# A change to a kernel

A Trainium2 kernel in raw Bass. Each change is traced through the code before it is run; then its result is given, and at the end why.

## The inputs

The reference program's inputs, by name, type and shape:

~~~text
x: float32 [8, 512, 256]
condB_tauraws: float32 [8]
cond_256: float32 [8, 64]
condB_bn2: float32 [8]
cond_1024: float32 [8, 256]
itok_B_0_2: int32 [8]
L0_cond_tau_ctx: float32 []
L0_cond_Wg: float32 [256, 512]
L0_cond_bg: float32 [256]
L0_cond_Wn1: float32 [64, 256]
L0_cond_bn1: float32 [64]
L0_cond_Wsoma: float32 [256, 256]
L0_cond_bsoma: float32 [256]
L0_cond_Wtemp: float32 [256, 256]
L0_cond_btemp: float32 [256]
L0_cond_Wout: float32 [256, 256]
L0_cond_gamma: float32 [256]
L0_cond_beta: float32 [256]
L1_cond_expert_wi: float32 [4, 256, 1024]
L1_cond_expert_wo: float32 [4, 1024, 256]
L1_cond_share_wi: float32 [3, 256, 1024]
L1_cond_share_wo: float32 [3, 1024, 256]
L1_cond_gate_vecs: float32 [3, 4]
L1_cond_gate_w1: float32 [1024, 256]
L1_cond_gate_w2: float32 [256, 4]
~~~

## The kernel

This version passes the check below. Parts that the changes do not touch are left out, as marked.

~~~python
from contextlib import ExitStack
import numpy as np
import concourse.bass as bass
from concourse import mybir
ALU = mybir.AluOpType
ACT = mybir.ActivationFunctionType
F32 = mybir.dt.float32
F32R = mybir.dt.float32r
I32 = mybir.dt.int32
AX_X = mybir.AxisListType.X
P = 128
B, T, E = 8, 512, 256
CT = E // P
D = 8
# ... lines 15 to 28 left out
NU = 4
TT = T // P
LN_EPS = 1e-5
W_N1, W_N2, W_GATE, W_SUM, W_SOMA, W_TEMP, W_OUT, W_ALL = np.cumsum(
    [0, CT * P, P, CT * E, CT * E, CT * E, CT * E, CT * E]).tolist()
W_PARTS = (slice(0, W_GATE), slice(W_GATE, W_SOMA), slice(W_SOMA, W_TEMP), slice(W_TEMP, W_ALL))
# ... lines 35 to 99 left out
HALF = T // 2
# ... lines 101 to 130 left out
def build(nc, x, w_ctx, params, types_row, types_all, shared_wi, shared_wo, expert_wi, expert_wo,
# ... lines 132 to 136 left out
    with ExitStack() as ctx:
        def sb(name, shape, dt=F32):
            return ctx.enter_context(nc.sbuf_tensor(name, shape, dt))
        def sem(name):
            return ctx.enter_context(nc.semaphore(name))
        def sems(name, n):
            return [sem(f"{name}{i}") for i in range(n)]
# ... lines 144 to 150 left out
        wc_hi = sb("wc_hi", [P, W_ALL], F32R)
        wc_lo = sb("wc_lo", [P, W_ALL], F32R)
# ... lines 153 to 162 left out
        alpha = sb("alpha", [P, D + 1])
# ... lines 164 to 181 left out
        normed = sb("normed", [P, TT, E])
# ... lines 183 to 186 left out
        gpart = sb("gpart", [P, E])
        gw2 = sb("gw2", [P, 4, E])
# ... lines 189 to 198 left out
        rstd = sb("rstd", [P, TT])
        eps = sb("eps", [P, 1])
        warmth = sb("warmth", [P, 1])
        ps_up = [ctx.enter_context(nc.psum_tensor(f"ps_up{i}", [P, T], F32)) for i in range(NU)]
        ps_down = [ctx.enter_context(nc.psum_tensor(f"ps_down{i}", [P, T], F32)) for i in range(CT)]
        ps_aux = [ctx.enter_context(nc.psum_tensor(f"ps_aux{i}", [P, T], F32)) for i in range(2)]
        par_loaded = sem("par_loaded")
        types_loaded = sem("types_loaded")
        wc_loaded = sems("wc_loaded", len(W_PARTS))
        ident_loaded = sem("ident_loaded")
        consts_ready = sem("consts_ready")
        consts_chain = sem("consts_chain")
        ones_ready = sem("ones_ready")
        alpha_exp = sem("alpha_exp")
        blend_ready = sem("blend_ready")
        wc_hi_ready = sem("wc_hi_ready")
        wc_ready = sems("wc_ready", len(W_PARTS))
        wi_loaded = sems("wi_loaded", 2)
        wo_loaded = sems("wo_loaded", 2)
        wi_landed = sems("wi_landed", 2)
        wo_landed = sems("wo_landed", 2)
        wi_kept = sems("wi_kept", 2)
        wo_kept = sems("wo_kept", 2)
        ex_loaded = sems("ex_loaded", 2)
        ex_hi_ready = sem("ex_hi_ready")
        ex_lo_ready = sem("ex_lo_ready")
        ex_kept = sems("ex_kept", 2)
# ... lines 226 to 235 left out
        aux_ready = sems("aux_ready", 2)
        aux_free = sems("aux_free", 2)
        x_loaded = sems("x_loaded", 2)
# ... lines 239 to 246 left out
        modb_loaded = sems("modb_loaded", 2)
# ... lines 248 to 279 left out
        last_stored = sems("last_stored", 2)
# ... lines 281 to 284 left out
        final_mixed = sems("final_mixed", 2)
        again_loaded = sems("again_loaded", 2)
# ... lines 287 to 302 left out
        open_modb_loaded = sems("open_modb_loaded", D - TURNED)
# ... lines 304 to 307 left out
        open_weights = sem("open_weights")
# ... lines 309 to 336 left out
        select = gpart[0:D, 0:OPEN_SPREAD * P].rearrange("d (s p) -> d s p", s=OPEN_SPREAD)
        raw_wc = y[:, :, :, :].rearrange("p i c t -> p (i c t)")
# ... lines 339 to 341 left out
        modt = gw2[:, 0, 0:TT * D].rearrange("p (t d) -> p t d", t=TT)
        scaled = [modb[:, i, :, :].rearrange("p d t -> p (d t)").rearrange("p (t e) -> p t e", t=TT) for i in range(2)]
        gpart_hi, gpart_lo = ct_hi[:, 0, 0:E], ct_lo[:, 0, 0:E]
        mod = normed[0:D, 0:T // E, :].rearrange("p t e -> p (t e)")
        open_mod_half = normed[0:D, T // E:2 * T // E, :].rearrange("p t e -> p (t e)")
# ... lines 347 to 354 left out
        turned = temporal[:, :, :].rearrange("p c (t a j) -> p a c t j", t=TT, a=4)
        def x_of(n):
            return xt[n % 2][:, :, :]
        def quarter(i):
            return slice(i * P // 4, (i + 1) * P // 4)
        def raw_part(i):
# ... lines 361 to 366 stand in the diff
            def run(b, parity, p, last, ending=None):
                for k in range(LAST_SLOTS if last else SLOTS):
                    if k == SLOTS:
                        p = ending
                    for s in p.steps(eng, k):
                        beside(s, k, p)
# ... lines 373 to 385 left out
        def slot_of(k, last):
# ... lines 387 to 389 left out
            return k, slice(0, T)
        again_wi = [(xg_hi, xg_lo), (ct_hi[:, :, :], ct_lo[:, :, :])]
        again_wo = [(wc_hi[:, 0:UT * E], wc_lo[:, 0:UT * E]),
# ... lines 393 to 401 left out
        def _(sp):
# ... lines 403 to 466 left out
            def load_x(m):
                if m > 1:
                    sp.wait_ge(x2_ready, (m - 1) * 2)
                sp.dma_start(x_of(m).rearrange("p c t -> p (c t)"), x[m]).then_inc(x_loaded[m % 2], 16)
# ... lines 471 to 494 left out
            def beside(step, k, p):
# ... lines 496 to 501 left out
                elif step.startswith("modb"):
# ... lines 503 to 505 left out
                    if q >= 2:
                        sp.wait_ge(ema_in, (n - 1) * (2 * D) + 4 * (q - 1))
# ... lines 508 to 513 left out
                elif step == "store1":
                    for c in range(CT):
                        sp.wait_ge(final_mixed[1], (NS + 1) * CT + c + 1)
                        sp.dma_start(out[f].rearrange("p (c t) -> p c t", c=CT)[:, c, half(1)], x2[:, p.f_parity, c, half(1)])\
                            .then_inc(last_stored[1], 16)
                elif step == "store":
                    sp.wait_ge(mixed, f * 8 + 8)
# ... lines 521 to 530 stand in the diff
            load_raw_wo(0)
            load_raw_wi(1)
            load_x(1)
            sp.dma_start(raw_part(3), w_ctx[0][:, W_PARTS[3]]).then_inc(wc_loaded[3], 16)
            load_raw_wo(1)
            sp.wait_ge(open_mod_ready, 1)
            sp.dma_start(open_mod_scratch, open_mod_half).then_inc(open_mod_stored, 16)
            sp.wait_ge(open_mod_stored, 16)
            for d in range(TURNED, D):
# ... lines 540 to 552 left out
        def _(pe):
# ... lines 554 to 557 left out
            def up_rest(ps, w_hi, parity, tokens):
                for c in range(CT):
                    mm = pe.matmul(ps, w_hi[c], x2_lo[:, parity, c, tokens], start=False, stop=c == CT - 1)
                return mm
            def up(b, at, parity, tokens=None, done=True, last=False):
# ... lines 563 to 590 left out
                mm = up_rest(ps, [weights(c)[0] for c in range(CT)], parity, tokens)
                if done:
                    mm.then_inc(up_done, 1)
            def down(b, at, last=False):
# ... lines 595 to 604 left out
                for c in range(CT):
# ... lines 606 to 619 left out
                    if SLOTS <= at < AGAIN:
                        bank = ps_aux[1][:, c * HALF:(c + 1) * HALF]
# ... lines 622 to 626 left out
                for bank, w, stop in banks:
                    mm = pe.matmul(bank, w, hid_lo[:, at % NU, tokens], start=False, stop=stop)
                mm.then_inc(down_done, 1)
# ... lines 630 to 637 left out
            def modulation(ps):
                at = slice(W_N2, W_N2 + P)
                pe.matmul(ps, wc_hi[:, at], modh_hi[:, :], start=True, stop=False)
                return pe.matmul(ps, wc_hi[:, at], modh_lo[:, :], start=False, stop=True)
            def project(p, stage, terms):
                for m in range(CT):
                    if later(p.aux[m][stage]):
                        pe.wait_ge(aux_free[m], p.aux[m][stage])
                    for i, (w, xh, xl) in enumerate(terms):
                        at = slice(w + m * P, w + (m + 1) * P)
# ... lines 648 to 655 stand in the diff
            def beside(step, k, p):
                n, f = p.n, p.f
                x_terms = lambda w: [(w + c * E, xg_hi[:, c, :], xg_lo[:, c, :]) for c in range(CT)]
                c_terms = lambda w: [(w + c * E, ct_hi[:, c, :], ct_lo[:, c, :]) for c in range(CT)]
                if step == "soma":
                    project(p, "soma", x_terms(W_SOMA))
                elif step == "mod_hidden":
# ... lines 663 to 665 left out
                    for c in range(CT):
                        at = slice(W_N1 + c * P, W_N1 + (c + 1) * P)
                        mm = product(ps_aux[0][:, :], wc_hi[:, at], wc_lo[:, at], xg_hi[:, c, :], xg_lo[:, c, :],
                                     c == 0, c == CT - 1)
                    mm.then_inc(aux_ready[0], 1)
                elif step == "mod":
                    if n == 1:
                        pe.wait_ge(open_soma1, CT)
                    pe.wait_ge(modh_split, n)
                    if n == 1:
                        pe.wait_ge(wc_ready[0], 1)
                    if later(p.aux[1]["mod"]):
                        pe.wait_ge(aux_free[1], p.aux[1]["mod"])
# ... lines 679 to 684 stand in the diff
                        gate_product(ps_aux[m], m, xh, xl, edge).then_inc(aux_ready[m], 1)
                elif step == "tgate":
                    if n == 1:
                        pe.wait_ge(wc_ready[3], 1)
                    pe.wait_ge(temp_hi_ready, n)
                    at = [[slice(W_TEMP + c * E + m * P, W_TEMP + c * E + (m + 1) * P) for c in range(CT)] for m in range(CT)]
                    for m in range(CT):
                        if later(p.aux[m]["tgate"]):
                            pe.wait_ge(aux_free[m], p.aux[m]["tgate"])
                        for c in range(CT):
                            pe.matmul(ps_aux[m][:, :], wc_hi[:, at[m][c]], ct_hi[:, c, :], start=c == 0, stop=False)
                            pe.matmul(ps_aux[m][:, :], wc_lo[:, at[m][c]], ct_hi[:, c, :], start=False, stop=False)
                    pe.wait_ge(temp_split, n)
                    for m in range(CT):
                        for c in range(CT):
                            mm = pe.matmul(ps_aux[m][:, :], wc_hi[:, at[m][c]], ct_lo[:, c, :], start=False, stop=c == CT - 1)
                        mm.then_inc(aux_ready[m], 1)
                elif step == "out":
                    pe.wait_ge(sg_hi_ready, n)
                    places = [(t, c, slice(t * P, (t + 1) * P), slice(W_OUT + c * E, W_OUT + (c + 1) * E))
                              for t in range(TT) for c in range(CT)]
                    for t, c, tok, at in places:
                        if t % 2 == 0 and c == 0 and later(p.aux[t // 2]["out"]):
                            pe.wait_ge(aux_free[t // 2], p.aux[t // 2]["out"])
                        place = ps_aux[t // 2][:, (t % 2) * E:(t % 2 + 1) * E]
                        pe.matmul(place, xg_hi[:, c, tok], wc_hi[:, at], start=t % 2 == 0 and c == 0, stop=False)
                        pe.matmul(place, xg_hi[:, c, tok], wc_lo[:, at], start=False, stop=False)
                    pe.wait_ge(sg_split, n)
                    for t, c, tok, at in places:
                        mm = pe.matmul(ps_aux[t // 2][:, (t % 2) * E:(t % 2 + 1) * E], xg_lo[:, c, tok], wc_hi[:, at],
                                       start=False, stop=t % 2 == 1 and c == CT - 1)
                        if t % 2 == 1 and c == CT - 1:
                            mm.then_inc(aux_ready[t // 2], 1)
                elif step == "turn":
                    pe.wait_ge(normed_ready, n)
                    for c in range(CT):
                        if later(p.aux[c]["turn"]):
                            pe.wait_ge(aux_free[c], p.aux[c]["turn"])
                        for t in range(TT):
                            mm = pe.transpose(ps_aux[c][:, t * P:(t + 1) * P], normed[:, t, c * P:(c + 1) * P], ident[:, :])
                        mm.then_inc(aux_ready[c], 1)
                elif step == "gate_hidden":
                    if later(p.aux[0]["gate_hidden"]):
                        pe.wait_ge(aux_free[0], p.aux[0]["gate_hidden"])
                    if final(f):
                        pe.wait_ge(gate_part, f * 8 + 8)
                        pe.matmul(ps_aux[0][:, 0:E], ones[:, :], gpart[:, :], start=True, stop=True).then_inc(aux_ready[0], 1)
# ... lines 732 to 743 left out
            def next_x_terms(bank, w, m):
# ... lines 745 to 750 left out
                for c in range(CT):
                    mm = context(bank[:, :], w + c * stride, x1_hi[:, c, :], x1_lo[:, c, :], c == 0, c == CT - 1, m)
# ... lines 753 to 762 left out
            def open_somas(m, tiles=range(CT)):
                for c in tiles:
                    mm = context(ps_down[m][:, :], W_SOMA + c * E, xg_hi[:, c, :], xg_lo[:, c, :], c == 0, c == CT - 1, m)
                if c == CT - 1:
                    mm.then_inc(open_soma, 1)
            def gates_back(c):
                pe.wait_ge(open_pre, CT)
                pe.wait_ge(gated_ready, c + 1)
                for t in range(TT):
                    mm = pe.transpose(ps_aux[t // 2][:, (t % 2) * E + c * P:(t % 2) * E + (c + 1) * P],
                                      gates[:, c, t * P:(t + 1) * P], ident[:, :])
                mm.then_inc(open_gates_back, 1)
            def turn_in(d):
# ... lines 776 to 780 left out
                for t in range(TT):
                    pe.wait_ge(open_scaled, i * TT + t + 1)
                    for c in range(CT):
                        mm = pe.transpose(ps_up[(d + 1) % 2 * CT + c][:, t * P:(t + 1) * P], scaled[i % 2][:, t, c * P:(c + 1) * P],
                                          ident[:, :])
                mm.then_inc(open_turned_in, 1)
            def open_gate(h):
                for c in range(CT):
                    pe.wait_ge(open_total, h * CT + c + 1)
                    for m in range(CT):
                        mm = pe.matmul((ps_aux, ps_up)[h][m][:, half(h)], late_wc[:, c * E + m * P:c * E + (m + 1) * P],
                                       open_total_of[:, c, half(h)], start=c == 0, stop=c == CT - 1)
                        if c == CT - 1:
                            mm.then_inc(open_tgate, 1)
            def open_project(h):
                for c in range(CT):
                    pe.wait_ge(open_sg, h * CT + c + 1)
                    for t in range(2):
                        mm = pe.matmul(ps_up[2 + h][:, t * E:(t + 1) * E], gates[:, c, (2 * h + t) * P:(2 * h + t + 1) * P],
                                       late_wc[:, CT * E + c * E:CT * E + (c + 1) * E], start=c == 0 and t == 0,
                                       stop=c == CT - 1 and t == 1)
                mm.then_inc(open_out, 1)
            def open_turn_back(h):
                bank = (ps_down[0], ps_up[2])[h]
                pe.wait_ge(open_total, 2 * CT)
                for t in range(2):
                    pe.wait_ge(open_normed, 2 * h + t + 1)
                    for c in range(CT):
                        mm = pe.transpose(bank[:, c * HALF + t * P:c * HALF + (t + 1) * P],
                                          normed[:, 2 * h + t, c * P:(c + 1) * P], ident[:, :])
                mm.then_inc(open_turn, 1)
            def opening():
                pe.wait_ge(ones_ready, 1)
                fill("x")
                pe.wait_ge(wc_loaded[0], 16)
                pe.wait_ge(x_loaded[0], 16)
                for c in range(CT):
# ... lines 818 to 826 stand in the diff
                pe.matmul(ps_up[1][:, :], raw_wc[0:H1, W_N2:W_N2 + P], modh[0:H1, :], start=True, stop=True).then_inc(open_mod, 1)
                pe.wait_ge(x_ready, 1)
                pe.wait_ge(wc_ready[1], 1)
                gate_product(ps_aux[1], 1, xg_hi_all, xg_lo_all).then_inc(open_wgate, 1)
                pe.wait_ge(open_select, OPEN_SPREAD)
                pe.wait_ge(mod_ready, 1)
# ... lines 833 to 835 left out
                for t in range(TT):
                    mm = pe.matmul(ps_up[1][:, t * D:(t + 1) * D], mod[:, t * P:(t + 1) * P], ident[0:D, 0:D], start=True,
                                   stop=True)
                mm.then_inc(open_modt_sum, 1)
                pe.wait_ge(wc_ready[2], 1)
# ... lines 841 to 853 left out
                pe.wait_ge(wc_loaded[3], 16)
# ... lines 855 to 858 left out
                next_x_terms(ps_aux[0], W_SOMA, 0).then_inc(open_x1_done, 1)
# ... lines 860 to 867 left out
                next_x_terms(ps_aux[1], W_SOMA, 1).then_inc(open_x1_done, 1)
# ... lines 869 to 873 left out
        def _(act):
            def hi(out_ap, in_ap):
                return act.activation(out_ap, in_ap, ACT.Copy)
            def both(t):
                return t[:, :, :]
            def wi_round(u):
# ... lines 880 to 884 left out
                hi(wi_hi[:, u % 2, :], raw_wi[:, u % 2, :]).then_inc(wi_hi_ready, 1)
            def wo_round(u):
# ... lines 887 to 891 left out
                hi(wo_hi[:, u % 2, :], raw_wo[:, u % 2, :]).then_inc(wo_hi_ready, 1)
            def late_weights_round():
                act.wait_ge(wc_loaded[3], 16)
                hi(wc_hi[:, W_PARTS[3]], late_wc).then_inc(wc_hi_ready, 1)
            def tile_round(j):
                act.wait_ge(ex_loaded[j % 2], 16 * (j // 2 + 1))
                if j == 1:
                    act.wait_ge(wc_ready[3], 1)
                hi(ex[:, j % 2, 0, :].bitcast(F32R), ex[:, j % 2, 1, :]).then_inc(ex_hi_ready, 1)
# ... lines 901 to 933 left out
            def beside(step, k, p):
                n, f = p.n, p.f
                if step == "next_x_hi":
                    act.wait_ge(x_loaded[(n + 1) % 2], ((n + 1) // 2 + 1) * 16)
                    hi(both(xg_hi), both(x_of(n + 1))).then_inc(x_hi_ready, 1)
# ... lines 939 to 943 left out
                elif step == "mod_hidden":
                    act.wait_ge(aux_ready[0], p.aux[0]["mod_hidden"] + 1)
                    act.activation(modh[:, :], ps_aux[0][:, :], ACT.Gelu, bias=col(C_BN1)).then_inc(aux_free[0], 1)
                    act.wait_ge(aux_free[0], p.aux[0]["mod_hidden"] + 1)
                    hi(modh_hi[:, :], modh[:, :]).then_inc(modh_hi_ready, 1)
# ... lines 949 to 963 left out
                elif step == "temp_hi":
                    act.wait_ge(ema_sum, (n - 1) * (2 * D) + 2 * D)
                    hi(both(ct_hi), both(temporal)).then_inc(temp_hi_ready, 1)
                elif step == "sg_hi":
                    act.wait_ge(sg_ready, (n - 1) * 2 + 2)
                    hi(both(xg_hi), both(gates)).then_inc(sg_hi_ready, 1)
# ... lines 970 to 979 left out
                elif step == "base":
                    act.wait_ge(gated_ready, n * CT + CT)
                    for c in range(CT):
                        act.activation(x_of(n)[:, c, :], x_of(n)[:, c, :], ACT.Identity, bias=col(C_BETA, c)).then_inc(base_ready, 1)
# ... lines 984 to 986 left out
                elif step == "x2_hi":
                    act.wait_ge(x2_ready, n * 2 + 2)
                    hi(both(x2_hi[:, p.n_parity, :, :]), both(x2[:, p.n_parity, :, :])).then_inc(x2_hi_ready, 1)
                elif step == "gate_part_hi":
                    act.wait_ge(gate_part, f * 8 + 8)
                    hi(gpart_hi, gpart[:, :]).then_inc(gate_part_hi_ready, 1)
# ... lines 993 to 999 left out
            def opening():
                act.wait_ge(par_loaded, 16)
                act.activation(alpha[:, :], par[:, C_TAU:C_TAU + D + 1], ACT.Exp).then_inc(alpha_exp, 1)
                act.wait_ge(consts_ready, 1)
                for c in range(CT):
                    act.activation(blend_w[:, c, :], par[:, C_BLEND + c * D:C_BLEND + (c + 1) * D], ACT.Exp,
                                   bias=soft[:, c:c + 1], accum_out=soft[:, 2 + c:3 + c]).then_inc(alpha_exp, 1)
                for t in range(TYPES):
                    act.activation(pairs[:, t, :], par[:, C_GV + t * NE:C_GV + (t + 1) * NE], ACT.Exp,
                                   bias=soft[:, 4 + t:5 + t], scale=10.0, accum_out=soft[:, 7 + t:8 + t])\
                        .then_inc(alpha_exp, 1)
                fetch_table(ACT.Gelu)
                act.wait_ge(x_loaded[0], 16)
                hi(both(xg_hi), both(x_of(0))).then_inc(x_hi_ready, 1)
# ... lines 1014 to 1021 stand in the diff
                fetch_table(ACT.Sigmoid)
                act.wait_ge(wc_loaded[2], 16)
                hi(wc_hi[:, W_PARTS[2]], raw_wc[:, W_PARTS[2]]).then_inc(wc_hi_ready, 1)
                def diagonals(d):
                    for c in range(CT):
                        at = d * CT + c
# ... lines 1028 to 1032 left out
                act.activation(mod[:, :], ps_up[1][0:D, :], ACT.Sigmoid, bias=par[0:D, C_BN2:C_BN2 + 1]).then_inc(mod_ready, 1)
# ... lines 1034 to 1044 left out
                def next_x_round():
                    act.wait_ge(x_loaded[1], 16)
                    hi(both(x1_hi), both(x_of(1))).then_inc(open_x1_hi, 1)
                def scale_gates(d):
# ... lines 1049 to 1053 left out
                    for t in range(TT):
                        act.activation(scaled[i % 2][:, t, :], ps_aux[t // 2][:, (t % 2) * E:(t % 2 + 1) * E], ACT.Copy,
# ... lines 1056 to 1074 left out
                def base(c):
                    act.activation(x2[:, 0, c, :], x_of(0)[:, c, :], ACT.Identity, bias=col(C_BETA, c)).then_inc(open_base, 1)
# ... lines 1077 to 1085 left out
                def x2_round(h):
                    for c in range(CT):
                        act.wait_ge((open_resid, x2_ready)[c], h + 1)
                        hi(x2_hi[:, 0, c, half(h)], x2[:, 0, c, half(h)]).then_inc(open_x2_hi, 1)
# ... lines 1090 to 1104 left out
                hi(modh_hi[:, :], modh[:, :]).then_inc(modh_hi_ready, 1)
                for c in range(CT):
                    act.wait_ge(open_x1_done, (1, 3)[c])
                    act.activation(soma[:, c, :], ps_aux[c][:, :], ACT.Gelu, bias=col(C_BSOMA, c)).then_inc(open_soma1, 1)
# ... lines 1109 to 1113 left out
        def _(dve):
            def lo(out_ap, in_ap, hi_ap):
                return dve.tensor_tensor(out_ap, in_ap, f32(hi_ap), ALU.subtract)
# ... lines 1117 to 1123 left out
            def wi_rest(u):
                dve.wait_ge(wi_hi_ready, u + 1)
                lo(wi_lo[:, u % 2, :], raw_wi[:, u % 2, :], wi_hi[:, u % 2, :]).then_inc(wi_ready, 1)
            def wo_rest(u):
                dve.wait_ge(wo_hi_ready, u + 1)
                lo(wo_lo[:, u % 2, :], raw_wo[:, u % 2, :], wo_hi[:, u % 2, :]).then_inc(wo_ready, 1)
            def tile_rest(j):
                dve.wait_ge(ex_hi_ready, j + 1)
                lo(ex[:, j % 2, 1, :].bitcast(F32R), ex[:, j % 2, 1, :], ex[:, j % 2, 0, :]).then_inc(ex_lo_ready, 1)
            def add_expert_b(b, tokens, done, tiles=range(CT)):
                dve.wait_ge(down_done, b * SLOTS + SLOTS)
                dve.wait_ge(y_ready, b * 8 + 8)
                for c in tiles:
                    dve.scalar_tensor_tensor(y[:, 0, c, tokens], ps_down[c][:, tokens], wa_now[:, 1:2], y[:, 0, c, tokens],
                                             ALU.mult, ALU.add).then_inc(done, 1)
# ... lines 1139 to 1169 left out
            def mix(f, parity, i):
# ... lines 1171 to 1173 left out
                for c in range(CT):
                    if at:
                        dve.wait_ge(mixed, f * 8 + (2 * at - 1 + c))
                    dve.scalar_tensor_tensor(x2[:, parity, c, :], y[:, y_at(i, parity), c, :], g[:, i:i + 1], x2[:, parity, c, :],
                                             ALU.mult, ALU.add).then_inc(mixed, 1)
            def final_add(h, at, parity, part, scale, tiles=range(CT)):
                for c in tiles:
                    if at:
                        dve.wait_ge(final_mixed[h], 2 * at - 1 + c)
                    dve.scalar_tensor_tensor(x2[:, parity, c, half(h)], part(c), scale, x2[:, parity, c, half(h)],
                                             ALU.mult, ALU.add).then_inc(final_mixed[h], 1)
            def final_part(step, parity):
                if step == "final_scale":
                    dve.wait_ge(gate_soft, (B - 1) * 6 + 6)
                    dve.tensor_scalar(final_w[:, :], wa_now[:, :], g[:, 0:1], None, ALU.mult).then_inc(final_scale, 1)
# ... lines 1189 to 1208 left out
            def ema_scan(n, d, c):
                dve.wait_ge(ema_in, (n - 1) * (2 * D) + (2 * d + 1 + c))
# ... lines 1211 to 1213 left out
            def beside(step, k, p):
                n, f = p.n, p.f
                if step == "next_x_lo":
                    dve.wait_ge(x_hi_ready, n + 1)
                    lo(both(xg_lo), both(x_of(n + 1)), both(xg_hi)).then_inc(x_ready, 1)
                elif step == "wgate_scan":
                    for c in range(CT):
                        dve.wait_ge(aux_ready[c], p.aux[c]["wgate"] + 1)
                        gate_scan(c).then_inc(aux_free[c], 1)
                        if n == 1 and c == 0:
                            dve.wait_ge(wc_hi_ready, 5)
                            lo(wc_lo[:, W_PARTS[3]], late_wc, wc_hi[:, W_PARTS[3]]).then_inc(wc_ready[3], 1)
                elif step == "mod_hidden_lo":
                    dve.wait_ge(modh_hi_ready, n)
                    lo(modh_lo[:, :], modh[:, :], modh_hi[:, :]).then_inc(modh_split, 1)
                elif step == "gated":
                    for c in range(CT):
                        dve.wait_ge(wgate_ready, (n - 1) * 2 + c + 1)
                        dve.tensor_tensor(gates[:, c, :], gates[:, c, :], x_of(n)[:, c, :], ALU.mult).then_inc(gated_ready, 1)
                elif step.startswith("ema_in"):
# ... lines 1234 to 1238 left out
                    for c in range(CT):
                        if d:
                            dve.wait_ge(ema_sum, (n - 1) * (2 * D) + (2 * d - 1 + c))
                        dve.scalar_tensor_tensor(trace_of(d)[:, c, :], modb[:, d // 2 % 2, d % 2, :], blend_w[:, c, d:d + 1],
                                                 gates[:, c, :], ALU.mult, ALU.mult).then_inc(ema_in, 1)
                    ema_scan(n, d, 0)
                elif step.startswith("ema_out"):
                    d = int(step[-1])
                    ema_scan(n, d, 1)
                    if d:
                        for c in range(CT):
                            dve.wait_ge(ema_trace, (n - 1) * (2 * D - 2) + (2 * d - 1 + c))
                            dve.tensor_tensor(temporal[:, c, :], trace[:, c, :], temporal[:, c, :], ALU.add).then_inc(ema_sum, 1)
                elif step == "temp_lo":
                    dve.wait_ge(temp_hi_ready, n)
                    lo(both(ct_lo), both(temporal), both(ct_hi)).then_inc(temp_split, 1)
                elif step == "sg":
                    for c in range(CT):
                        dve.wait_ge(aux_free[c], p.aux[c]["tgate"] + 1)
                        dve.tensor_tensor(gates[:, c, :], gates[:, c, :], soma[:, c, :], ALU.mult).then_inc(sg_ready, 1)
                elif step == "sg_lo":
                    dve.wait_ge(sg_hi_ready, n)
                    lo(both(xg_lo), both(gates), both(xg_hi)).then_inc(sg_split, 1)
                elif step == "ln_stats":
                    for t in range(TT):
                        dve.wait_ge(aux_ready[t // 2], p.aux[t // 2]["out"] + 1)
                        dve.bn_stats(stats[:, t, :], ps_aux[t // 2][:, (t % 2) * E:(t % 2 + 1) * E]).then_inc(stats_ready, 1)
# ... lines 1266 to 1288 left out
                elif step == "residual":
# ... lines 1290 to 1292 left out
                    for c in range(CT):
                        dve.scalar_tensor_tensor(x2[:, p.n_parity, c, :], temporal[:, c, :], col(C_GAMMA, c), x_of(n)[:, c, :],
                                                 ALU.mult, ALU.add).then_inc(x2_ready, 1)
# ... lines 1296 to 1304 left out
                elif step == "gate_part":
# ... lines 1306 to 1308 left out
                    for i, q in ((6, 0), (7, 1)):
                        dve.wait_ge(gate_part, f * 8 + i)
                        dve.scalar_tensor_tensor(gpart[:, :], gw1[:, q, :], y[:, 0, q, 0:1], gpart[:, :], ALU.mult,
                                                 ALU.add).then_inc(gate_part, 1)
                elif step == "gate_part_lo":
                    dve.wait_ge(gate_part, f * 8 + 8)
                    dve.wait_ge(gate_part_hi_ready, f + 1)
                    lo(gpart_lo, gpart[:, :], gpart_hi).then_inc(gate_part_split, 1)
# ... lines 1317 to 1326 left out
                elif step == "gate_soft":
                    dve.wait_ge(gate_sig, f + 1)
                    dve.tensor_scalar(gexp[:, :], gsig[:, :], -1.0, 1.0, ALU.mult, ALU.add).then_inc(gate_soft, 1)
# ... lines 1330 to 1332 left out
                    dve.tensor_tensor(gexp[:, :], gexp[:, :], gsig[:, :], ALU.mult).then_inc(gate_soft, 1)
                    dve.wait_ge(gate_soft, f * 6 + 3)
                    dve.tensor_reduce(gsum[:, :], gexp[:, :], AX_X, ALU.add).then_inc(gate_soft, 1)
# ... lines 1336 to 1338 left out
                    dve.tensor_scalar(g[:, :], gexp[:, :], grec[:, :], None, ALU.mult).then_inc(gate_soft, 1)
# ... lines 1340 to 1397 left out
            def open_gated(c):
                dve.wait_ge(open_wsig, c + 1)
                dve.tensor_tensor(gates[:, c, :], gates[:, c, :], x_of(0)[:, c, :], ALU.mult).then_inc(gated_ready, 1)
            def open_input(d, c):
# ... lines 1402 to 1404 left out
                dve.scalar_tensor_tensor(open_traces[d % len(open_traces)][:, c, :], modulation, 0.5, gates[:, c, :],
                                         ALU.add, ALU.mult).then_inc(open_in_dve, 1)
            def open_scan(d, c, tokens=slice(0, T)):
# ... lines 1408 to 1421 left out
                dve.tensor_tensor_scan(buf[:, c, tokens], alpha[:, d:d + 1].broadcast_to([P, tokens.stop - tokens.start]), into,
                                       first, ALU.mult, ALU.add).then_inc(open_trace, 1)
            def open_total_end(h, c):
# ... lines 1425 to 1428 left out
                dve.scalar_tensor_tensor(open_total_of[:, c, half(h)], open_traces[d % len(open_traces)][:, c, half(h)],
                                         blend_w[:, c, d:d + 1], ps_down[c][:, half(h)], ALU.mult, ALU.add)\
                    .then_inc(open_total, 1)
            def open_somatic(h, c):
                dve.wait_ge(open_tsig, h * CT + c + 1)
                dve.tensor_tensor(gates[:, c, half(h)], gates[:, c, half(h)], soma[:, c, half(h)], ALU.mult).then_inc(open_sg, 1)
            def open_norm_in(h):
                dve.wait_ge(open_out, h + 1)
                for t in range(2):
                    dve.bn_stats(stats[:, 2 * h + t, :], ps_up[2 + h][:, t * E:(t + 1) * E]).then_inc(open_stats, 1)
# ... lines 1439 to 1442 left out
            def open_norm_out(h, between=None):
# ... lines 1444 to 1447 left out
                for t in range(2):
# ... lines 1449 to 1451 left out
                    dve.tensor_scalar(normed[:, at, :], ps_up[2 + h][:, t * E:(t + 1) * E], meanvar[:, at, 0:1],
                                      rstd[:, at:at + 1], ALU.subtract, ALU.mult).then_inc(open_normed, 1)
            def open_residual(h):
                dve.wait_ge(open_turn, h + 1)
                for c in range(CT):
                    dve.wait_ge(open_base, c + 1)
                    dve.scalar_tensor_tensor(x2[:, 0, c, half(h)], (ps_down[0], ps_up[2])[h][:, c * HALF:(c + 1) * HALF],
                                             col(C_GAMMA, c), x2[:, 0, c, half(h)], ALU.mult, ALU.add)\
                        .then_inc((open_resid, x2_ready)[c], 1)
            def open_x2_lo(h):
                dve.wait_ge(open_x2_hi, (h + 1) * CT)
                return lo(x2_lo[:, 0, :, half(h)], x2[:, 0, :, half(h)], x2_hi[:, 0, :, half(h)])
# ... lines 1464 to 1482 stand in the diff
                        .then_inc(open_select, 1)
                dve.wait_ge(open_wgate, 1)
                gate_scan(0).then_inc(open_pre, 1)
                dve.wait_ge(wc_hi_ready, 4)
                lo(wc_lo[:, W_PARTS[2]], raw_wc[:, W_PARTS[2]], wc_hi[:, W_PARTS[2]]).then_inc(wc_ready[2], 1)
                open_gated(0)
                lo(wc_lo[:, 0:W_N2], raw_wc[:, 0:W_N2], wc_hi[:, 0:W_N2])
                at = slice(W_N2, W_N2 + P)
                lo(wc_hi[H1:P, at], raw_wc[H1:P, at], wc_hi[H1:P, at]).then_inc(wc_ready[0], 1)
                dve.wait_ge(open_wgate, 2)
                gate_scan(1).then_inc(open_pre, 1)
                open_input(0, 0)
                open_gated(1)
# ... lines 1496 to 1501 stand in the diff
                open_scan(D - 1, 0, half(0))
                open_scan(D - 1, 1, half(0))
                for c in range(CT):
                    open_total_end(0, c)
                for c in range(CT):
                    open_scan(D - 1, c, half(1))
# ... lines 1508 to 1512 left out
                lo(x1_lo, x_of(1), x1_hi).then_inc(open_x1_split, 1)
# ... lines 1514 to 1528 left out
            lo(modh_lo[:, :], modh[:, :], modh_hi[:, :]).then_inc(modh_split, 1)
# ... lines 1530 to 1536 left out
        def _(pool):
# ... lines 1538 to 1553 left out
            for d in range(TURNED, D):
                pool.wait_ge(open_modb_loaded[d - TURNED], 16)
                for c in range(CT):
                    pool.wait_ge(gated_ready, c + 1)
                    pool.tensor_tensor(open_traces[d][:, c, :], open_modb[d - TURNED], gates[:, c, :], ALU.mult)\
# ... lines 1559 to 1568 left out
def kernel(**inputs):
    import concourse.bacc as bacc
    from concourse.bass_utils import run_bass_kernel_spmd
    a = {k: np.asarray(v) for k, v in inputs.items()}
    def rows(w):
        k, n = w.shape[0] // P, w.shape[1]
        return w.reshape(k, P, n).transpose(1, 0, 2).reshape(P, k * n)
    def cols(v):
        return v.reshape(-1, P).T
    def padded(w, r, c):
        out = np.zeros((r, c), np.float32)
        out[:w.shape[0], :w.shape[1]] = w
        return out
# ... lines 1582 to 1588 stand in the diff
        cols(a["L0_cond_beta"]), np.tile(a["L0_cond_bn1"][:, None], (2, 1)), padded(a["condB_bn2"][:, None], P, 1),
        a["cond_1024"].reshape(D, CT, P).transpose(2, 1, 0).reshape(P, CT * D),
        every(np.concatenate([a["condB_tauraws"], a["L0_cond_tau_ctx"].reshape(1)])),
        every(a["L1_cond_gate_vecs"])], axis=1)
    def wi_units(w):
        return w.reshape(-1, CT, P, 2, UF).transpose(0, 3, 2, 1, 4).reshape(-1, 2, P, CT * UF)
    def wo_units(w):
        return w.reshape(-1, 2, UT, P, E).transpose(0, 1, 3, 2, 4).reshape(-1, 2, P, UT * E)
    sent = {
        "x": a["x"].reshape(B, T, CT, P).transpose(0, 3, 2, 1).reshape(B, P, CT * T),
        "w_ctx": np.stack([w_ctx, padded(np.eye(P, dtype=np.float32), P, w_ctx.shape[1])]),
        "params": params,
        "types_row": a["itok_B_0_2"].reshape(1, B),
# ... lines 1602 to 1606 left out
        "gate_w1": rows(a["L1_cond_gate_w1"]),
# ... lines 1608 to 1611 left out
    for name, v in sent.items():
        v = np.ascontiguousarray(v)
# ... lines 1614 to 1618 left out
    got = np.asarray(r.results[0]["out_t"])
    return np.ascontiguousarray(got.reshape(B, P, CT, T).transpose(0, 3, 2, 1).reshape(B, T, E))
~~~

## The check

Each version is built for the chip and then run in the instruction-level simulator with its race detector on. The run must end, and the outputs must be finite and agree with the reference within bounds. A version can fail by a data race, a semaphore race, a deadlock, NaN or inf, wrong values, a read of memory that it has not written, or a refusal by the build. The simulator fills memory that was never written with NaN and refuses most reads of bytes that still belong to an earlier tile. The race detector takes semaphore waits and drains, with what follows from them, as order. Queue order serves between TensorE's matmuls and transposes, except in the row-tile case below; on another engine it does not order a compute instruction's write after an earlier compute instruction's read, whatever the distance. It also counts as data races, when nothing orders them, two engines on one PSUM bank and 32-partition quadrant, reads included; two matmuls from different row tiles of one tiling mode into one bank and quadrant; and two Pool instructions in which different Q7 cores both read or both write the same 16 partitions, the cores being counted from each operand's start partition. A wait on an engine's compute instruction covers its earlier compute instructions. Most reads of SBUF or PSUM bytes last written under another tensor's name are refused, padding included.

## Change 1, to the kernel above

~~~diff
--- before.py
+++ after.py
@@ -361,6 +361,11 @@
             return late_wc if i == 3 else raw_wc[:, W_PARTS[i]]
         def half(h):
             return slice(h * HALF, (h + 1) * HALF)
+        def gate_half(m):
+            return slice(W_GATE + m * CT * E, W_GATE + (m + 1) * CT * E)
+        def gate_block(of_sum, c, m):
+            start = W_GATE + ((m * 2 + of_sum) * CT + c) * P
+            return slice(start, start + P)
         def col(c, i=0):
             return par[:, c + i:c + i + 1]
         def drive(eng, mixture, beside):
@@ -521,10 +526,10 @@
                     sp.dma_start(out[f], x2[:, p.f_parity, :, :].rearrange("p c t -> p (c t)")).then_inc(out_stored, 16)
             sp.dma_start(par[:, :], params).then_inc(par_loaded, 16)
             load_x(0)
-            for i in range(3):
-                sp.dma_start(raw_part(i), w_ctx[0][:, W_PARTS[i]]).then_inc(wc_loaded[i], 16)
+            for i, at in ((0, W_PARTS[0]), (1, gate_half(0)), (1, gate_half(1)), (2, W_PARTS[2])):
+                sp.dma_start(raw_wc[:, at], w_ctx[0][:, at]).then_inc(wc_loaded[i], 16)
             sp.dma_start(ident[:, :], w_ctx[1][:, 0:P]).then_inc(ident_loaded, 16)
-            sp.wait_ge(wc_loaded[1], 16)
+            sp.wait_ge(wc_loaded[1], 32)
             load_raw_wi(0)
             sp.dma_start(types_sb[:, :], types_row).then_inc(types_loaded, 16)
             sp.dma_start(types_b[:, :], types_all).then_inc(types_loaded, 16)
@@ -648,8 +653,8 @@
                         mm = product(ps_aux[m][:, :], wc_hi[:, at], wc_lo[:, at], xh, xl, i == 0, i == len(terms) - 1)
                     mm.then_inc(aux_ready[m], 1)
             def gate_product(ps, m, xh, xl, edge=EDGE):
-                for i, (w, c, back) in enumerate(((W_SUM, 0, 0), (W_GATE, 0, 1), (W_GATE, 1, 1), (W_SUM, 1, 0))):
-                    at = slice(w + c * E + m * P, w + c * E + (m + 1) * P)
+                for i, (c, back) in enumerate(((0, 0), (0, 1), (1, 1), (1, 0))):
+                    at = gate_block(1 - back, c, m)
                     tokens = slice(edge - back, edge - back + T)
                     mm = product(ps[:, :], wc_hi[:, at], wc_lo[:, at], xh[:, c, tokens], xl[:, c, tokens], i == 0, i == 3)
                 return mm
@@ -679,6 +684,8 @@
                     modulation(ps_aux[1][:, :]).then_inc(aux_ready[1], 1)
                 elif step == "wgate":
                     xh, xl, edge = (xg_hi_all, xg_lo_all, EDGE) if n > 1 else (x1_hi_all, x1_lo_all, EDGE1)
+                    if n == 1:
+                        pe.wait_ge(wc_ready[1], 2)
                     for m in range(CT):
                         if later(p.aux[m]["wgate"]):
                             pe.wait_ge(aux_free[m], p.aux[m]["wgate"])
@@ -818,9 +825,9 @@
                     mm = pe.matmul(ps_up[0][:, :], raw_wc[:, W_N1 + c * P:W_N1 + (c + 1) * P], x_of(0)[:, c, :], start=c == 0,
                                    stop=c == CT - 1)
                 mm.then_inc(open_hidden, 1)
-                for i, (w, c, back) in enumerate(((W_SUM, 0, 0), (W_GATE, 0, 1), (W_GATE, 1, 1), (W_SUM, 1, 0))):
+                for i, (c, back) in enumerate(((0, 0), (0, 1), (1, 1), (1, 0))):
                     pe.wait_ge(open_weights, 1 + back)
-                    mm = pe.matmul(ps_aux[0][:, back:T], raw_wc[:, w + c * E:w + c * E + P], x_of(0)[:, c, 0:T - back],
+                    mm = pe.matmul(ps_aux[0][:, back:T], raw_wc[:, gate_block(1 - back, c, 0)], x_of(0)[:, c, 0:T - back],
                                    start=i == 0, stop=i == 3)
                 mm.then_inc(open_wgate, 1)
                 pe.wait_ge(open_modh, 1)
@@ -1014,8 +1021,8 @@
                 act.wait_ge(open_hidden, 1)
                 act.activation(modh[:, :], ps_up[0][:, :], ACT.Gelu, bias=col(C_BN1)).then_inc(open_modh, 1)
                 act.wait_ge(open_weights, 2 * CT)
-                for at in (slice(W_SUM, W_SOMA), slice(W_GATE, W_SUM)):
-                    hi(wc_hi[:, at], raw_wc[:, at]).then_inc(wc_hi_ready, 1)
+                for m in (1, 0):
+                    hi(wc_hi[:, gate_half(m)], raw_wc[:, gate_half(m)]).then_inc(wc_hi_ready, 1)
                 act.wait_ge(wc_loaded[0], 16)
                 hi(wc_hi[:, W_PARTS[0]], raw_wc[:, W_PARTS[0]]).then_inc(wc_hi_ready, 1)
                 act.wait_ge(warm, 1)
@@ -1464,19 +1471,21 @@
             def opening():
                 maxima_and_decays()
                 blend_weights()
-                dve.wait_ge(wc_loaded[1], 16)
-                to_x, to_ctx = slice(W_GATE, W_SUM), slice(W_SUM, W_SOMA)
-                for m in range(CT):
-                    of_x, of_ctx = (raw_wc[:, at].rearrange("p (c e) -> p c e", c=CT)[:, :, m * P:(m + 1) * P]
-                                    for at in (to_x, to_ctx))
-                    dve.tensor_tensor(of_ctx, of_x, of_ctx, ALU.add).then_inc(open_weights, 1)
-                    dve.tensor_scalar(of_x, of_x, alpha[:, D:D + 1], -1.0, ALU.mult, ALU.mult).then_inc(open_weights, 1)
+                def gate_weights(m):
+                    dve.wait_ge(wc_loaded[1], 16 * (m + 1))
+                    of_x, of_ctx = (slice(gate_block(s, 0, m).start, gate_block(s, CT - 1, m).stop) for s in range(2))
+                    dve.tensor_tensor(raw_wc[:, of_ctx], raw_wc[:, of_x], raw_wc[:, of_ctx], ALU.add).then_inc(open_weights, 1)
+                    dve.tensor_scalar(raw_wc[:, of_x], raw_wc[:, of_x], alpha[:, D:D + 1], -1.0, ALU.mult, ALU.mult)\
+                        .then_inc(open_weights, 1)
+                def gate_rest(m):
+                    at = gate_half(m)
+                    dve.wait_ge(wc_hi_ready, 2 - m)
+                    lo(wc_lo[:, at], raw_wc[:, at], wc_hi[:, at]).then_inc(wc_ready[1], 1)
+                gate_weights(0)
                 dve.wait_ge(x_hi_ready, 1)
                 lo(both(xg_lo), both(x_of(0)), both(xg_hi)).then_inc(x_ready, 1)
-                for i, at in enumerate((to_ctx, to_x)):
-                    dve.wait_ge(wc_hi_ready, 1 + i)
-                    last = lo(wc_lo[:, at], raw_wc[:, at], wc_hi[:, at])
-                last.then_inc(wc_ready[1], 1)
+                gate_weights(1)
+                gate_rest(1)
                 dve.wait_ge(ident_loaded, 16)
                 for d in range(OPEN_SPREAD):
                     dve.tensor_scalar(select[:, d, :], ones[0:D, :], ident[0:D, d:d + 1], None, ALU.mult)\
@@ -1496,6 +1505,7 @@
                 open_scan(0, 0)
                 open_input(0, 1)
                 open_scan(0, 1)
+                gate_rest(0)
                 for d in range(1, D - 1):
                     for c in range(CT):
                         open_scan(d, c)
@@ -1582,7 +1592,7 @@
     def every(v):
         return np.tile(v.reshape(1, -1), (P, 1))
     w_ctx = np.concatenate([
-        rows(np.tile(a["L0_cond_Wn1"].T, (1, 2))), padded(np.tile(a["cond_256"].T, (2, 1)), P, P), rows(a["L0_cond_Wg"].T),
+        rows(np.tile(a["L0_cond_Wn1"].T, (1, 2))), padded(np.tile(a["cond_256"].T, (2, 1)), P, P), rows(a["L0_cond_Wg"].T).reshape(P, 2, CT, CT, P).transpose(0, 3, 1, 2, 4).reshape(P, 4 * E),
         rows(a["L0_cond_Wsoma"].T), rows(a["L0_cond_Wtemp"].T), rows(a["L0_cond_Wout"].T)], axis=1)
     params = np.concatenate([
         cols(a["L0_cond_bg"]), cols(a["L0_cond_bsoma"]), cols(a["L0_cond_btemp"]), cols(a["L0_cond_gamma"]),
~~~

### Trace

1. The diff, hunk by hunk.
- Helpers: `gate_half(m)` is a 512-column slice from W_GATE; `gate_block(of_sum, c, m)` is 128 columns.
- SP opening: part 1 is now two DMAs, both incrementing `wc_loaded[1]`; SP's own wait goes from 16 to 32.
- PE `gate_product`: indexes `wc_hi`/`wc_lo` by block.
- PE `wgate`: new wait `wc_ready[1] >= 2` for n == 1.
- PE opening: `raw_wc` indexed by block into `ps_aux[0]`.
- ACT opening: rounding by halves, m = 1 then 0, on `wc_hi_ready`.
- DVE opening: `gate_weights(0)`, x remainder, `gate_weights(1)`, `gate_rest(1)`, and later `gate_rest(0)`; semaphores `open_weights`, `wc_ready[1]`.
- Host: column permutation of the Wg block.

2. Geometry. E = 256, CT = 2, P = 128. `gate_half(0)` is W_GATE+0..512 and `gate_half(1)` is W_GATE+512..1024. `gate_block(s, c, m)` starts at ((2m+s)*2+c)*128. For m = 0 the starts are x: 0, 128 and sum: 256, 384. For m = 1 they are x: 512, 640 and sum: 768, 896. W_SOMA = W_GATE + 1024, so everything stays inside part 1, and each half holds exactly its own m.

3. Does the host produce that order? `rows(Wg.T)` gives [P, 4*256] with k = s*2+c outermost and e = m*128+j inside. `.reshape(P, 2, CT, CT, P)` is (p, s, c, m, j), and `.transpose(0, 3, 1, 2, 4)` is (p, m, s, c, j). The offset is m*512 + s*256 + c*128 + j, equal to `gate_block`. The width 4*E = 1024 is unchanged. Values agree.

4. Does `gate_product` still pair correctly? The old list was (SUM,0,0), (GATE,0,1), (GATE,1,1), (SUM,1,0). The new one has `1 - back` as of_sum: s = 1 for back 0 and s = 0 for back 1, with the same c and back. The PE opening uses m = 0, as before. Its waits `open_weights >= 1 + back` need the sum block (1) and the scaled x block (2) of m = 0. `gate_weights(0)` gives increments 1 and 2 in that order. Closed by `gate_weights(0)` coming first.

5. DVE operands in `gate_weights`. For m = 0, `of_x` is W_GATE+0..256 and `of_ctx` is +256..512: [128, 256] fp32 SBUF operands, both starting at partition 0, so legal and quadrant-equal. The second instruction writes `of_x`, which the first reads, with no wait between them. The stated detector rule makes that a question. The pair of instructions and the bytes' roles are carried over from the version that passes, only made contiguous, so the change adds no new kind of hazard. It is not proved safe by that; it is just not a difference introduced here.

6. ACT rounding counts. ACT waits `open_weights >= 4`, reached after both `gate_weights`. It then rounds m = 1 (`wc_hi_ready` = 1) and m = 0 (2), then part 0 (3) and part 2 (4); part 3 makes 5. `gate_rest(1)` waits 2-1 = 1 and `gate_rest(0)` waits 2. The later waits 4 and 5 are unchanged and still meet the right increments.

7. `wc_ready[1]`. It was one increment and is now two, both from DVE in queue order: m = 1 gives 1, m = 0 gives 2. PE's opening waits 1 and then runs `gate_product(ps_aux[1], 1, ...)`, which reads only m = 1 blocks, 512..1023. Both its `wc_hi` half (through `gate_rest(1)`'s wait on ACT) and its `wc_lo` half are written. In `wgate` at n = 1 both m are used, and the added `wait_ge(wc_ready[1], 2)` covers m = 0. Any other waiter on `wc_ready[1]`, such as one guarding reuse of the raw area, would stand in lines left out. Whether `raw_wc` half 0 survives until the late `gate_rest(0)` also depends on omitted lines.

8. Is there a cycle? DVE: `gate_weights(0)` needs the first half; x remainder needs `x_hi_ready` 1, given by ACT after `x_loaded[0]`; `gate_weights(1)` needs the second half; `gate_rest(1)` needs ACT, which needs `open_hidden` from PE, and PE issues that before any `open_weights` wait. `gate_rest(0)` needs `wc_hi_ready` 2, which ACT reaches without needing DVE after `open_weights` = 4. No cycle is visible.

9. The load counts. SP runs `for i, at in ((0, W_PARTS[0]), (1, gate_half(0)), (1, gate_half(1)), (2, W_PARTS[2]))` and issues each `sp.dma_start(raw_wc[:, at], ...).then_inc(wc_loaded[i], 16)` with no wait between them. The first SP wait is `sp.wait_ge(wc_loaded[1], 32)`, after all four and the ident load. So the two gate DMAs are in flight together, both adding to `wc_loaded[1]`.
DVE's first trip, m = 0, is `dve.wait_ge(wc_loaded[1], 16 * (m + 1))`, that is 16. Its total is 32 once both land.
Does 16 mean that half 0 has landed? Each load is [128, 512], so it spreads over 16 engines, each posting +1 after its own share. The Trainium skill's DMA page, "Why a DMA increments its semaphore by 16", says that with two DMAs in flight on one semaphore the threshold can pass before the first has fully landed, because the second's early completions fill the count. Example: 13 increments from half 0 plus 3 from half 1 make 16 while three engines' partitions of half 0 are not in place.

10. Could another edge order it? Being issued from one SP queue does not help: the same page says DMAs on one engine or queue are not ordered in completion. Before `gate_weights(0)`, DVE runs `maxima_and_decays()` and `blend_weights()`, which concern params; part of that is left out, but the printed purpose of the DVE wait is to be the guard for these bytes. SP's 32-wait comes after both issues, so it cannot separate them. For the wait to be unambiguous, DMA 2 would have to be issued after DMA 1's completion is observed, and no printed line does that.

11. The second trip, m = 1, waits 32, the full sum, and is sound. The `wc_loaded[0]` and `wc_loaded[2]` waits have one DMA each. In the earlier version `wc_loaded[1]` also had one DMA for its wait of 16, so the ambiguity is new.

12. Weighing. Layout, counts of `open_weights`, `wc_hi_ready` and `wc_ready[1]`, and the operands hold on the printed lines. The fault is the wait for 16 on `wc_loaded[1]`, which increments of either of two unordered DMAs can satisfy. It is structural, present on every schedule, and sits at the start of DVE's work. The unguarded read of half 0 is its consequence, so a semaphore race is the expected first report, ahead of a data race on `raw_wc`.

Verdict before the run: it fails with a semaphore race (chance of passing: 6 in 100).

### Result

The version failed with a semaphore race.

~~~text
SemaphoreRace: DVE (I-8379) waits for semaphore $103 wc_loaded1 >= 16, which can be met by SP (I-55) (incremented it to 16) and also by SP (I-56) (incremented it to 32): on hardware the wait may pass after either.
~~~

## Trying a fix

Steps 9 and 10 found this. The message's SP (I-55) and (I-56) are the loads of `gate_half(0)` and `gate_half(1)`, and its DVE wait for 16 is the one in `gate_weights(0)`. A repair must order the second load's increments after the first 16; an SP wait does so without another semaphore.

~~~diff
--- before.py
+++ after.py
@@ -527,7 +527,9 @@
             sp.dma_start(par[:, :], params).then_inc(par_loaded, 16)
             load_x(0)
-            for i, at in ((0, W_PARTS[0]), (1, gate_half(0)), (1, gate_half(1)), (2, W_PARTS[2])):
+            for i, at in ((0, W_PARTS[0]), (1, gate_half(0)), (2, W_PARTS[2])):
                 sp.dma_start(raw_wc[:, at], w_ctx[0][:, at]).then_inc(wc_loaded[i], 16)
             sp.dma_start(ident[:, :], w_ctx[1][:, 0:P]).then_inc(ident_loaded, 16)
+            sp.wait_ge(wc_loaded[1], 16)
+            sp.dma_start(raw_wc[:, gate_half(1)], w_ctx[0][:, gate_half(1)]).then_inc(wc_loaded[1], 16)
             sp.wait_ge(wc_loaded[1], 32)
             load_raw_wi(0)
~~~

The second half is issued only after the first 16 increments, so 16 means half 0 and 32 means both. Part 2 and the identity are issued before that wait, which depends only on a load already issued, so no cycle arises. The totals stay 16 and 32. The remaining risk is a hidden second fault: `gate_rest(0)` reads `raw_wc` late, and left-out lines may reuse those bytes or wait on `wc_ready[1]` for 1. Chance of passing: 80 in 100.

The patched version passed the check.

The pass confirms the cause and a cure with more order than needed: SP now holds back the load of half 1 until half 0 has landed, which gives up their overlap. "A repair must order the second load's increments" is too strong, since a semaphore per half would also do. The forecast's risk about reused bytes and other waiters was a guess at left-out lines, and no such fault showed. The patched version was not run on a chip.

## Why change 1 failed

The deciding rule is on the Trainium skill's DMA page: each engine posts its own +1, so a count of 16 fed by two loads in flight does not show that the first has landed. Before the change one load fed this semaphore.

The result on a chip could be wrong as well: the skill page reports stale partitions for this pattern on trn2, and here DVE could add and scale weights of half 0 not yet loaded. This kernel on a chip: not run.

The trace in hindsight. Step 9 decided it, with the right pair and the right counts: 16 awaited, 32 in total, and 13 + 3 = 16 as a valid mix.

Step 10's "DMA 2 would have to be issued after DMA 1's completion is observed" holds only while both loads share `wc_loaded[1]`. The patch takes that course; a semaphore per load would let both stay in flight.

Step 5 left the DVE write of `of_x` after its read open. The patched version keeps those two lines and passes, so the checker accepts them; why is not shown. Step 7's doubts about omitted waiters and about the raw half surviving until `gate_rest(0)` rested on left-out lines; that pass settles them for the simulator only.

To carry over. When one DMA is split into several that stay in flight on the same semaphore, check every wait below the new total, since only the full sum shows that any particular piece has landed; a semaphore per piece allows an early wait.
